# A change to a kernel

A Trainium2 kernel in raw Bass. Each change is traced through the code before it is run; then its result is given, and at the end why.

## The inputs

From the reference program:

~~~python
kernel_name = 'mk_gnn_preln_d4_gnn_r32_425d8b'
~~~

The reference program's inputs, by name, type and shape:

~~~text
x: float32 [50000, 64]
src: int32 [50000]
dst: int32 [50000]
edge_attr_8: float32 [50000, 8]
L1_gnn_pp_W: float32 [64, 64]
L1_gnn_pp_b: float32 [64]
L1_gnn_pi_W1: float32 [128, 64]
L1_gnn_pi_b1: float32 [64]
L1_gnn_pi_W2: float32 [64, 512]
L1_gnn_ii_W: float32 [64, 64]
L1_gnn_ii_b: float32 [64]
L2_gnn_W0: float32 [64, 64]
L2_gnn_eps0: float32 []
L2_gnn_W1: float32 [64, 64]
L2_gnn_eps1: float32 []
L2_gnn_Wm: float32 [64, 64]
L3_gnn_W1: float32 [128, 64]
L3_gnn_b1: float32 [64]
L3_gnn_W2: float32 [128, 64]
L3_gnn_b2: float32 [64]
~~~

## The kernel

This version passes the check below. Parts that the changes do not touch are left out, as marked.

~~~python
import concourse.bass as bass
from concourse import mybir
from contextlib import ExitStack
P = 128
NODES = 50000
EDGES = 50000
D = 64
COLS = 392
NPAD = P * COLS
BCOLS = 4
BLOCKS = COLS // BCOLS
BW = BCOLS * P
ETILES = 392
EPAD = P * ETILES
TILES = ETILES + BLOCKS
SLOTS = P * TILES
BASIS = 8
FS = 3 + BASIS
FD = 2
U = 14
HU = U // 2
CC = 8
CHUNKS = COLS // CC
CE = CC * D
# ... lines 25 to 27 left out
EPS = 1e-5
CONST_COLS = 128 + 2 * 98
W_NAMES = ["pp", "w1a", "w1b", "g0", "g1", "gm", "s1a", "s1x", "s2a", "s2x"]
def build_program(nc, x_in, src_in, dst_in, attr_in, consts32, consts16, weights, w2t, iiw,
# ... lines 32 to 34 left out
    ALU, ACT, AX = mybir.AluOpType, mybir.ActivationFunctionType, mybir.AxisListType
# ... lines 36 to 45 left out
    with ExitStack() as ctx:
        def sb(name, shape, dt=f32):
            return ctx.enter_context(nc.sbuf_tensor(name, shape, dt))
        def sem(name):
            return ctx.enter_context(nc.semaphore(name))
        acc = sb("acc", [P, COLS * D])
# ... lines 52 to 61 stand in the diff
        own_s = sb("own_s", [P, TILES], i32)
# ... lines 63 to 69 stand in the diff
        pre_inc, pre_exc = c32[0:BLOCKS, P:P + 98], c32[0:BLOCKS, P + 98:P + 196]
        lower16, ones16 = mats16[:, 0:P], mats16[:, P:2 * P]
        W = {n: w_sb[:, i * P:(i + 1) * P] for i, n in enumerate(W_NAMES)}
        b_pi1, b_ii, b_s1, b_s2 = (vecs[:, i * D:(i + 1) * D] for i in range(4))
        b_pp, ep0, ep1 = (vecs[:, 4 * D + i:4 * D + i + 1] for i in range(3))
        phase_end = sem("phase_end")
        const_in, edges_in, filled = sem("const_in"), sem("edges_in"), sem("filled")
        dve_step = sem("dve_step")
        deg_oh, deg_mm = sem("deg_oh"), sem("deg_mm")
        pe_prep, dve_prep, act_prep = sem("pe_prep"), sem("dve_prep"), sem("act_prep")
        rk_oh = [sem(f"rk_oh{s}") for s in range(2)]
        rk_mm = [sem(f"rk_mm{s}") for s in range(2)]
        rk_row = [sem(f"rk_row{s}") for s in range(2)]
        rk_pay = [sem(f"rk_pay{s}") for s in range(2)]
        rk_cum = [sem(f"rk_cum{s}") for s in range(2)]
        rk_dve = sem("rk_dve")
        sent = [[sem(f"sent{s}{u}") for u in range(G4)] for s in range(2)]
        issuing = sem("issuing")
# ... lines 88 to 101 stand in the diff
        acc_used, cleared = sem("acc_used"), sem("cleared")
        centered, squared, var_ready, root_ready = (
            sem(n) for n in ("centered", "squared", "var_ready", "root_ready"))
        x_ready, turned, turned_sb, multiplied = (sem(n) for n in ("x_ready", "turned", "turned_sb", "multiplied"))
        pp_done, p1_ready = sem("pp_done"), sem("p1_ready")
# ... lines 107 to 112 left out
        def wait_past(e, s, v):
            if isinstance(v, int) and v <= 0:
                return
            e.wait_ge(s, v)
# ... lines 117 to 124 left out
        nf, q_p, r_m, q_b, rem_b, t1 = (scratch(E2) for _ in range(6))
# ... lines 126 to 168 left out
        def prep_vector(e):
            steps = [0]
            def step(ins):
                steps[0] += 1
# ... lines 173 to 179 stand in the diff
            v.memset(row128[0:1, :], 128.0)
# ... lines 181 to 186 stand in the diff
            def divmod_(a, n, q, r):
                step(v.tensor_scalar(t1, a, 1.0 / n, None, ALU.mult))
                step(v.tensor_copy(ti, t1))
                step(v.tensor_copy(q, ti))
                step(v.scalar_tensor_tensor(r, q, -float(n), a, ALU.mult, ALU.add))
                for op, bound, sign in ((ALU.is_lt, 0.0, -1.0), (ALU.is_ge, float(n), 1.0)):
                    step(v.tensor_scalar(t1, r, bound, sign, op, ALU.mult))
# ... lines 194 to 226 left out
            v.tensor_copy(tl_w[0:BLOCKS, :].rearrange("b (s p) -> b s p", s=2),
                          tl[0:BLOCKS, :].unsqueeze(2).to_broadcast([BLOCKS, 2, P])).then_inc(dve_prep, 1)
# ... lines 229 to 231 left out
            for s in range(2):
                ins = v.tensor_scalar(cmp16[0:BLOCKS, s * TILES:(s + 1) * TILES], iota16[0:BLOCKS, 0:TILES],
                                      end_t[0:BLOCKS, s:s + 1], None, ALU.is_ge)
            ins.then_inc(dve_prep, 1)
            e.wait_ge(pe_prep, 3)
            for s in range(2):
                ins = v.tensor_scalar(block_at[0:1, s, :].rearrange("p (k u) -> p k u", u=8)[:, :, 0:HU],
                                      PS[0:1, 2560 + 512 * s:2560 + 512 * s + TILES].rearrange("p (k u) -> p k u", u=HU),
                                      float(BLOCKS - 1), float(BCOLS * D), ALU.min, ALU.mult)
            step(ins)
            step(v.tensor_tensor(t1[:, 0:COLS], deg[:, 0:COLS], deg[:, COLS:], ALU.add))
            v.tensor_scalar(t1[:, COLS:], t1[:, 0:COLS], 1.0, None, ALU.max).then_inc(dve_prep, 1)
            e.wait_ge(act_prep, 1)
            step(v.reciprocal(dinv[:, :], nf[:, 0:COLS]))
            step(v.tensor_scalar(t1[:, 0:COLS], t1[:, 0:COLS], 1.0, None, ALU.is_ge))
            step(v.tensor_tensor(dinv[:, :], dinv[:, :], t1[:, 0:COLS], ALU.mult))
# ... lines 248 to 254 stand in the diff
                ins.then_inc(rk_dve, 1)
                e.wait_ge(rk_dve, before + n[0])
            def group(g, before):
                n[0] = 0
# ... lines 259 to 263 left out
                for s in range(2):
# ... lines 265 to 269 left out
                    v.tensor_tensor(cum[s], cum[s], csum[s], ALU.add).then_inc(rk_cum[s], 1)
# ... lines 271 to 304 left out
        def prep_tensor(e):
            mm = nc.tensor.matmul
# ... lines 307 to 319 left out
            for s in range(2):
                ins = mm(PS[0:BLOCKS, 1024 + s:1025 + s], degb[:, s * BLOCKS:(s + 1) * BLOCKS], ones32,
                         start=True, stop=True)
            ins.then_inc(pe_prep, 1)
            e.wait_ge(dve_prep, 3)
            for s in range(2):
                mm(PS[0:BLOCKS, 1536 + s:1537 + s], pre_inc, tl[0:BLOCKS, s:s + 1], start=True, stop=True)
                ins = mm(PS[:, 2048 + s * BLOCKS:2048 + (s + 1) * BLOCKS], tl_w[0:BLOCKS, s * P:(s + 1) * P],
                         pre_exc, start=True, stop=True)
            ins.then_inc(pe_prep, 1)
            e.wait_ge(dve_prep, 4)
            for s in range(2):
                ins = mm(PS[:, 2560 + 512 * s:2560 + 512 * s + TILES], ones16[0:BLOCKS, :],
# ... lines 333 to 339 stand in the diff
                for s in range(2):
                    ps = PS[:, 512 * s:512 * s + G4 * BLOCKS]
                    ps3 = ps.rearrange("p (u b) -> p u b", u=G4)
                    e.wait_ge(rk_oh[s], g + 1)
                    wait_past(e, rk_cum[s], g)
                    mm(ps, lower16, oh_b[s], start=True, stop=False, skip_group_check=True)
# ... lines 346 to 357 left out
        def prep_gpsimd(e):
            e.wait_ge(filled, 32)
            def group(g):
                for s in range(2):
                    e.wait_ge(rk_row[s], g + 1)
                    e.wait_ge(rk_pay[s], g + 1)
                    e.sem_inc(issuing, 1)
# ... lines 365 to 379 left out
        def ring(n, dt=f32):
            nonlocal wp
            words = n // 2 if dt in (f16, bf16) else n
            wp += words
            a = work[:, wp - words:wp]
# ... lines 385 to 391 stand in the diff
        rows2 = [ring(HU * D) for _ in range(2)]
# ... lines 393 to 403 stand in the diff
                self.table, self.idx, self.key, self.side, self.table2 = table, idx, key, side, table2
                self.t0, self.h0 = k * TILES, k * HALVES
                self.g0 = plain * LOOPS * 16 * HU
                self.s0 = plain * HALVES
        def sums(par):
            return PS[:, 512 * par:512 * par + BCOLS * D]
        def tile_sum(e, q, t, par, part3):
            e.wait_ge(onehot_ready, q.t0 + t + 1)
            wait_past(e, added, q.t0 + t - 1)
            for j in range(BCOLS):
                for k in range(3):
                    ins = nc.tensor.matmul(sums(par)[:, j * D:(j + 1) * D], onehot[par][:, j * P:(j + 1) * P],
                                           part3[:, k * D:(k + 1) * D], start=(k == 0), stop=(k == 2))
            ins.then_inc(sum_ready, 1)
        def make_onehot(e, q, t, par):
            wait_past(e, sum_ready, q.t0 + t - 1)
            nc.vector.tensor_scalar(onehot[par], iota_w, q.key[:, ds(t, 1)], None,
                                    ALU.is_equal).then_inc(onehot_ready, 1)
        def add_tile(e, q, t, par, where):
            e.wait_ge(sum_ready, q.t0 + t + 1)
            wait_past(e, added, q.t0 + t)
            a = acc[:, ds(where, BCOLS * D)]
            nc.vector.tensor_tensor(a, a, sums(par), ALU.add).then_inc(added, 1)
        def load_blocks(e, q, half, regs):
            e.load(regs, block_at[0:1, q.side, ds(half * 8, 8)])
            return [e.snap(r, min_val=0, max_val=(BLOCKS - 1) * BCOLS * D) for r in regs[0:HU]]
        def pass_gpsimd(e, q):
            def body(i):
                for h in range(2):
# ... lines 433 to 450 stand in the diff
        def pass_scalar(e, q):
            def stage_half(half, h):
                e.copy(stage[h][:, 0:HU], q.idx[:, ds(half * HU, HU)]).then_inc(staged, 1)
            def split(i, h, stages):
                half = 2 * i + h
                hi, mid, lo = (parts[h].rearrange("p (u k d) -> p u k d", k=3, d=D)[:, :, k, :] for k in range(3))
                r = rows[h].rearrange("p (u d) -> p u d", d=D)
                e.wait_ge(got[h], q.g0 + 16 * HU * (i + 1))
                wait_past(e, sum_ready, q.t0 + (half - 1) * HU)
                e.copy(hi, r).then_inc(part_hi, 1)
                if stages:
                    stage_half(half + 2, h)
                e.wait_ge(part_r1, q.s0 + half + 1)
                e.copy(mid, r).then_inc(part_mid, 1)
                e.wait_ge(part_r2, q.s0 + half + 1)
                e.copy(lo, r).then_inc(parts_ready, 1)
# ... lines 467 to 485 left out
        def pass_vector(e, q, regs):
            def rest(half, h, k):
                got_part, signal = ((part_hi, part_r1), (part_mid, part_r2))[k]
                r = rows[h].rearrange("p (u d) -> p u d", d=D)
                part = parts[h].rearrange("p (u k d) -> p u k d", k=3, d=D)[:, :, k, :]
                e.wait_ge(got_part, q.s0 + half + 1)
                nc.vector.tensor_tensor(r, r, part, ALU.subtract).then_inc(signal, 1)
            def half_step(half, h, splits, last=False):
                at = load_blocks(e, q, half - 1, regs)
                for u in range(HU):
                    t, par = (half - 1) * HU + u, (h + 1 + u) % 2
                    if not (last and u == HU - 1):
                        make_onehot(e, q, t + 1, 1 - par)
                    add_tile(e, q, t, par, at[u])
                    if splits and u in (0, 2):
                        rest(half, h, u // 2)
            rest(0, 0, 0)
            rest(0, 0, 1)
            make_onehot(e, q, 0, 0)
            half_step(1, 1, True)
            with e.Fori(1, LOOPS) as i:
# ... lines 507 to 634 stand in the diff
            return work[:, k * CE:(k + 1) * CE]
        def two(k):
            return [buf(k), buf(k + 1)]
        def c3(a):
            return a.rearrange("p (c d) -> p c d", d=D)
# ... lines 640 to 644 left out
        O1, O2, O3 = two(6), two(8), two(10)
        XIN, XT = two(12), two(14)
        CEN, SQ, TMP = buf(16), buf(17), buf(18)
        P1T = two(2)
        TURNED = PS[:, 0:CE]
        MULT = [[PS[:, 1024 * (h + 1) + 512 * k:1024 * (h + 1) + 512 * k + CE] for k in range(2)] for h in range(2)]
        PP = PS[:, 512:512 + CE]
        mean, var, rstd, root = (st[:, k, :] for k in range(4))
# ... lines 653 to 668 left out
        def exists(n):
            return not isinstance(n, int) or 0 <= n < CHUNKS
# ... lines 671 to 678 left out
        def dense_sync(e, ph):
# ... lines 680 to 691 left out
            def store2(n, h):
                e.wait_ge(v2_done, ph.m0 + n + 1)
                e.wait_ge(e_done, ph.m0 + n + 1)
                for a, t in zip((O2, O3), ph.out2):
                    e.dma_start(chunk_of(per_partition(t), n), a[h]).then_inc(stored2[h], 16)
            def step(n, h, j):
                if exists(n + 3):
                    load1(n + 3, 1 - h, j)
                if exists(n + 2) and ph.out1:
                    store1(n + 2, h)
                if exists(n + 1) and ph.in2:
                    load2(n + 1, 1 - h, j)
                if exists(n) and ph.out2:
                    store2(n, h)
            over_chunks(e, step)
            for h in range(2):
# ... lines 708 to 710 left out
                if ph.out2:
                    e.wait_ge(stored2[h], ph.s2[h] + 16 * len(ph.out2) * n)
        def dense_gpsimd(e, ph):
            if not ph.uses_acc or ph.k == LAST:
                return
# ... lines 716 to 737 stand in the diff
                    if ph.out1:
# ... lines 739 to 763 stand in the diff
        def finish(e, ph, n):
# ... lines 765 to 816 stand in the diff
            v.tensor_scalar(XIN[h], TMP, 0.0, None, ALU.max).then_inc(x_ready, 1)
# ... lines 818 to 824 stand in the diff
            link(v.tensor_tensor(c3(O1[h]), c3(TMP), feat(b_s2), ALU.add))
            finish(e, ph, n)
        def dense_tensor(e, ph, weights_of):
            mm = nc.tensor.matmul
            def turn(n, h):
                e.wait_ge(x_ready, ph.m0 + n + 1)
                wait_past(e, turned_sb, ph.m0 + n)
                for g in range(PAIRS):
                    ins = nc.tensor.transpose(TURNED[:, g * P:(g + 1) * P], XIN[h][:, g * P:(g + 1) * P], ident)
                ins.then_inc(turned, 1)
            def multiply(n, h, src, w):
                wait_past(e, v2_done, ph.m0 + n - 1)
                wait_past(e, e_done, ph.m0 + n - 1)
                for g in range(PAIRS):
                    for k, name in enumerate(w):
                        ins = mm(MULT[h][k][:, g * P:(g + 1) * P], src[:, g * P:(g + 1) * P], W[name],
                                 start=True, stop=True)
                ins.then_inc(multiplied, 1)
            def step(n, h, j):
                if ph.k == 2:
                    if exists(n):
                        e.wait_ge(turned_sb, ph.m0 + n + 1)
                        wait_past(e, p1_ready, n)
                        mm(PP, W["pp"], XT[h], start=True, stop=True).then_inc(pp_done, 1)
                    if exists(n + 1):
                        turn(n + 1, 1 - h)
                    if exists(n):
                        e.wait_ge(p1_ready, n + 1)
                        multiply(n, h, P1T[h], weights_of)
                    return
                if exists(n + 1):
                    turn(n + 1, 1 - h)
                if exists(n):
                    e.wait_ge(turned_sb, ph.m0 + n + 1)
                    multiply(n, h, XT[h], weights_of)
            over_chunks(e, step)
        def dense_scalar(e, ph, evacuate):
            def norm_part(n):
# ... lines 863 to 869 stand in the diff
                e.copy(XT[h], TURNED).then_inc(turned_sb, 1)
            def step(n, h, j):
                if exists(n + 1) and ph.prods:
                    copy_turned(n + 1, 1 - h)
                if ph.k == 2 and exists(n):
                    e.wait_ge(pp_done, n + 1)
                    wait_past(e, multiplied, ph.m0 + n - 1)
                    e.activation(P1T[h], PP, ACT.Tanh, bias=b_pp).then_inc(p1_ready, 1)
                if exists(n + 2) and ph.norm:
                    norm_part(n + 2)
                if exists(n) and ph.prods:
                    e.wait_ge(multiplied, ph.m0 + n + 1)
                    wait_past(e, stored2[h], ph.s2[h] + 16 * len(ph.out2) * j)
                    evacuate(e, n, h)
            if ph.prods or ph.norm:
                over_chunks(e, step)
        def evac(which, out_bufs):
            def run(e, n, h):
                e.copy(out_bufs[h], MULT[h][which]).then_inc(e_done, 1)
# ... lines 889 to 918 left out
        def _(e):
# ... lines 920 to 927 left out
        def _(e):
# ... lines 929 to 937 left out
        def _(e):
# ... lines 939 to 947 left out
        def _(e):
# ... lines 949 to 958 left out
        def _(e):
            regs = [e.alloc_register(f"block_at_{u}") for u in range(8)]
# ... lines 961 to 968 left out
def kernel(**inputs):
# ... lines 970 to 974 left out
    def pair(w):
# ... lines 976 to 979 left out
    def rows(v):
        return np.tile(v[None, :], (P, 1))
# ... lines 982 to 995 left out
    w1, s1, s2 = a["L1_gnn_pi_W1"], a["L3_gnn_W1"], a["L3_gnn_W2"]
    blocks = {"pp": a["L1_gnn_pp_W"], "w1a": w1[:D], "w1b": w1[D:], "g0": a["L2_gnn_W0"].T,
              "gm": a["L2_gnn_Wm"].T, "g1": a["L2_gnn_W1"].T, "s1x": s1[:D], "s1a": s1[D:],
              "s2x": s2[:D], "s2a": s2[D:]}
    vectors = np.concatenate(
        [rows(a["L1_gnn_pi_b1"]), rows(a["L1_gnn_ii_b"]), rows(a["L3_gnn_b1"]), rows(a["L3_gnn_b2"]),
         np.tile(a["L1_gnn_pp_b"], 2)[:, None], np.tile(a["L2_gnn_eps0"].reshape(1, 1), (P, 1)),
         np.tile(a["L2_gnn_eps1"].reshape(1, 1), (P, 1)), np.zeros((P, 1), f)], 1)
    arrays = {
# ... lines 1005 to 1011 stand in the diff
    arrays = {f"in_{n}": np.ascontiguousarray(v) for n, v in arrays.items()}
    args = [nc.dram_tensor(n, v.shape, mybir.dt.from_np(v.dtype), kind="ExternalInput").ap()
            for n, v in arrays.items()]
    args.append(nc.dram_tensor("out", (NPAD, D), mybir.dt.float32, kind="ExternalOutput").ap())
# ... lines 1016 to 1018 left out
~~~

## The check

Each version is built for the chip and then run in the instruction-level simulator with its race detector on. The run must end, and the outputs must be finite and agree with the reference within bounds. A version can fail by a data race, a semaphore race, a deadlock, NaN or inf, wrong values, a read of memory that it has not written, or a refusal by the build. The simulator fills memory that was never written with NaN and refuses most reads of bytes that still belong to an earlier tile. The race detector takes semaphore waits and drains, with what follows from them, as order. Queue order serves between TensorE's matmuls and transposes, except in the row-tile case below; on another engine it does not order a compute instruction's write after an earlier compute instruction's read, whatever the distance. It also counts as data races, when nothing orders them, two engines on one PSUM bank and 32-partition quadrant, reads included; two matmuls from different row tiles of one tiling mode into one bank and quadrant; and two Pool instructions in which different Q7 cores both read or both write the same 16 partitions, the cores being counted from each operand's start partition. A wait on an engine's compute instruction covers its earlier compute instructions. Most reads of SBUF or PSUM bytes last written under another tensor's name are refused, padding included.

## Change 1, to the kernel above

~~~diff
--- before.py
+++ after.py
@@ -52,10 +52,11 @@
         work = sb("work", [P, 19 * CE])
         iota16 = sb("iota16", [P, 512], f16)
         mats16 = sb("mats16", [P, 2 * P], f16)
+        ident16 = sb("ident16", [P, P], bf16)
         c32 = sb("c32", [P, CONST_COLS])
         w_sb = sb("w_sb", [P, len(W_NAMES) * P])
-        small64 = sb("small64", [D, D + 512])
-        vmix = sb("vmix", [D, BASIS * D])
+        small64 = sb("small64", [D, D + BASIS * P])
+        vmix = sb("vmix", [P, 3, BASIS * D], bf16)
         vecs = sb("vecs", [P, 4 * D + 4])
         key_s, key_d = sb("key_s", [P, TILES]), sb("key_d", [P, TILES])
         idx_s, idx_d = sb("idx_s", [P, TILES], i32), sb("idx_d", [P, TILES], i32)
@@ -63,7 +64,8 @@
         basis = sb("basis", [P, TILES, BASIS])
         block_at = sb("block_at", [1, 2, TILES // HU * 8], i32)
         dinv, rdeg = sb("dinv", [P, COLS]), sb("rdeg", [P, COLS])
-        zero = sb("zero", [P, 1])
+        consts = sb("consts", [P, 2])
+        zero, eps_sb = consts[:, 0:1], consts[:, 1:2]
         st = sb("st", [P, 4, CC])
         PS = ctx.enter_context(nc.psum_tensor("PS", [P, 4096], f32))
         ident = c32[:, 0:P]
@@ -88,14 +90,16 @@
         tab_in = sem("tab_in")
         staged = sem("staged")
         got = [sem(f"got{h}") for h in range(2)]
-        got_tile = [sem(f"got_tile{u}") for u in range(U)]
-        got_tile2 = [sem(f"got_tile2_{u}") for u in range(U)]
+        got_ends = [sem(f"got_ends{h}") for h in range(2)]
         part_hi, part_r1, part_mid, part_r2, parts_ready = (
             sem(n) for n in ("part_hi", "part_r1", "part_mid", "part_r2", "parts_ready"))
-        msg_hi, msg_r1, msg_mid, msg_r2 = (sem(n) for n in ("msg_hi", "msg_r1", "msg_mid", "msg_r2"))
+        h_sum, h_hi, h_r1, h_mid, h_r2, h_parts = (
+            sem(n) for n in ("h_sum", "h_hi", "h_r1", "h_mid", "h_r2", "h_parts"))
+        m_high, m_hi, m_r1, m_mid, m_r2, m_parts = (
+            sem(n) for n in ("m_high", "m_hi", "m_r1", "m_mid", "m_r2", "m_parts"))
         onehot_ready, sum_ready, added = sem("onehot_ready"), sem("sum_ready"), sem("added")
-        h_ready, ht_mm, ht_ready, z_mm, z_used, pre_ready, msg_ready = (
-            sem(n) for n in ("h_ready", "ht_mm", "ht_ready", "z_mm", "z_used", "pre_ready", "msg_ready"))
+        ht_mm, ht_ready, z_mm, z_used, pre_ready = (
+            sem(n) for n in ("ht_mm", "ht_ready", "z_mm", "z_used", "pre_ready"))
         in1_loaded, in2_loaded, stored1, stored2 = (
             [sem(f"{n}_{h}") for h in range(2)] for n in ("in1_loaded", "in2_loaded", "stored1", "stored2"))
         v1_step, v1_done, v2_done, e_done = (sem(n) for n in ("v1_step", "v1_done", "v2_done", "e_done"))
@@ -173,7 +177,8 @@
                 ins.then_inc(dve_step, 1)
                 e.wait_ge(dve_step, steps[0])
             v = nc.vector
-            v.memset(zero[:, :], 0.0)
+            v.memset(zero, 0.0)
+            v.memset(eps_sb, D * D * EPS)
             v.memset(block_at[:, :, :], 0)
             v.memset(fill, -1.0).then_inc(dve_prep, 1)
             v.memset(ones32, 1.0)
@@ -181,6 +186,7 @@
             for s in range(2):
                 v.memset(cum[s], 0.0)
             e.wait_ge(const_in, 16 * 7)
+            v.tensor_copy(ident16[:, :], ident)
             step(v.tensor_scalar(vecs[:, 4 * D + 1:4 * D + 3], vecs[:, 4 * D + 1:4 * D + 3], 1.0, None, ALU.add))
             e.wait_ge(edges_in, 48)
             step(v.tensor_copy(nf, ed_i))
@@ -248,7 +254,14 @@
             step(v.tensor_scalar(rdeg[:, :], deg[:, 0:COLS], 1.0, None, ALU.max))
             step(v.reciprocal(rdeg[:, :], rdeg[:, :]))
             e.wait_ge(pe_prep, 4)
-            step(v.tensor_copy(vmix[:, :], PS[0:D, 3584:4096]))
+            vm = t1[:, 0:BASIS * D]
+            step(v.tensor_copy(vm, PS[:, 3584:4096]))
+            step(v.tensor_copy(vmix[:, 0, :], vm))
+            step(v.tensor_tensor(vm, vm, vmix[:, 0, :], ALU.subtract))
+            step(v.tensor_copy(vmix[:, 1, :], vm))
+            step(v.tensor_tensor(vm, vm, vmix[:, 1, :], ALU.subtract))
+            v.tensor_copy(vmix[0:D, 2, :], vm[0:D, :])
+            step(v.tensor_copy(vmix[D:, 2, :], vmix[D:, 0, :]))
             n = [0]
             def link(ins, before):
                 n[0] += 1
@@ -333,7 +346,7 @@
                          cmp16[0:BLOCKS, s * TILES:(s + 1) * TILES], start=True, stop=True)
             ins.then_inc(pe_prep, 1)
             for b in range(BASIS):
-                ins = mm(PS[0:D, 3584 + b * D:3584 + (b + 1) * D], small64[:, D + b * D:D + (b + 1) * D],
+                ins = mm(PS[:, 3584 + b * D:3584 + (b + 1) * D], small64[:, D + b * P:D + (b + 1) * P],
                          small64[:, 0:D], start=True, stop=True)
             ins.then_inc(pe_prep, 1)
             def group(g):
@@ -385,7 +398,6 @@
             return a if dt == f32 else a.bitcast(dt)
         HALVES = TILES // HU
         LOOPS = TILES // U
-        LAG = 7
         stage = [ring(HU + 1, i32) for _ in range(2)]
         stage2 = [ring(HU + 1, i32) for _ in range(2)]
         rows = [ring(HU * D) for _ in range(2)]
@@ -393,11 +405,13 @@
         parts = [ring(HU * 3 * D, bf16) for _ in range(2)]
         onehot = [ring(BW, bf16) for _ in range(2)]
         iota_w = iota16[:, 0:BW]
-        h_r = [ring(D) for _ in range(2)]
-        ht_r = [ring(P) for _ in range(2)]
+        hparts = [ring(HU * 3 * D, bf16) for _ in range(2)]
+        mparts = parts
+        ht_r = [ring(2 * P, bf16) for _ in range(2)]
         zb_r = [ring((BASIS + 1) * D) for _ in range(2)]
-        pre_r = [ring(D) for _ in range(2)]
-        msg_r = [ring(D) for _ in range(HU)]
+        pre_r = [ring(HU * D) for _ in range(2)]
+        HT = [PS[:, 1024 + 512 * k:1024 + 512 * k + P].bitcast(bf16) for k in range(2)]
+        Z = [PS[:, 2048 + 512 * k:2560 + 512 * k] for k in range(2)]
         assert max(wo, wp) <= 19 * CE
         class Pass:
             def __init__(self, table, idx, key, side, k, plain, table2=None):
@@ -433,18 +447,18 @@
                     e.wait_ge(staged, q.h0 + 2 * i + h + 1)
                     if q.table2 is None:
                         wait_past(e, parts_ready, q.s0 + 2 * i + h - 1)
+                    else:
+                        wait_past(e, h_parts, 2 * i + h - 1)
                     e.sem_inc(issuing, 1)
                     for u in range(HU):
                         if q.table2 is not None:
-                            wait_past(e, h_ready, (i - 1) * U + h * HU + u + 1)
-                            e.sem_inc(issuing, 1)
                             e.indirect_dma_start(out=rows2[h][:, u * D:(u + 1) * D], out_offset=None, in_=q.table2,
                                                  in_offset=bass.IndirectOffsetOnAxis(
-                                                     ap=stage2[h][:, u:u + 1], axis=0)).then_inc(got_tile2[h * HU + u], 16)
+                                                     ap=stage2[h][:, u:u + 1], axis=0)).then_inc(got_ends[h], 16)
                         e.indirect_dma_start(out=rows[h][:, u * D:(u + 1) * D], out_offset=None, in_=q.table,
                                              in_offset=bass.IndirectOffsetOnAxis(
                                                  ap=stage[h][:, u:u + 1], axis=0)).then_inc(
-                            got[h] if q.table2 is None else got_tile[h * HU + u], 16)
+                            got[h] if q.table2 is None else got_ends[h], 16)
             body(0)
             with e.Fori(1, LOOPS) as i:
                 body(i)
@@ -507,128 +521,151 @@
                 half_step(2 * i, 0, True)
                 half_step(2 * i + 1, 1, True)
             half_step(HALVES, 0, False, last=True)
+        STEPS = HALVES + 3
+        def there(half):
+            return not isinstance(half, int) or 0 <= half < HALVES
+        def over_steps(e, step):
+            for k in range(4):
+                step(k, k % 2)
+            with e.Fori(2, HALVES // 2 - 1) as i:
+                step(2 * i, 0)
+                step(2 * i + 1, 1)
+            for k in range(HALVES - 2, STEPS):
+                step(k, k % 2)
+        def next_tile(k, h, u):
+            t = (k - 1) * HU + u + 1
+            if isinstance(t, int) and not 0 <= t < TILES:
+                return None
+            return (t, 1 - h, u + 1) if u + 1 < HU else (t, h, 0)
+        def in_parts(a):
+            return a.rearrange("p (u k d) -> p u k d", k=3, d=D)
+        def in_tiles(a):
+            return a.rearrange("p (u d) -> p u d", d=D)
         def edge_tensor(e, q):
             mm = nc.tensor.matmul
-            def turn(t, par):
-                e.wait_ge(h_ready, t + 1)
+            def turn(t, par, slot, u):
+                if isinstance(t, int) or u == 0:
+                    e.wait_ge(h_parts, t // HU + 1 if isinstance(t, int) else q.half_now)
                 wait_past(e, ht_ready, t - 1)
-                mm(PS[0:D, 1024 + 512 * par:1024 + 512 * par + P], h_r[par], ident,
-                   start=True, stop=True).then_inc(ht_mm, 1)
+                three = in_parts(hparts[slot])[:, u, :, :]
+                for k, pair in enumerate((three[:, 0:2, :], three[:, 0:3:2, :])):
+                    ins = nc.tensor.transpose(HT[par][:, k * P:(k + 1) * P], pair, ident16[:, :])
+                ins.then_inc(ht_mm, 1)
             def mix(t, par):
                 e.wait_ge(ht_ready, t + 1)
                 wait_past(e, z_used, t - 1)
-                mm(PS[:, 2048 + 512 * par:2560 + 512 * par], ht_r[par][0:D, :], vmix[:, :],
-                   start=True, stop=True).then_inc(z_mm, 1)
-            def scatter(t, par, slot):
-                e.wait_ge(msg_ready, t + 1)
-                tile_sum(e, q, t, par, msg_part[slot])
-            def body(i):
-                for u in range(U):
-                    t = i * U + u
-                    early = t if isinstance(t, int) else LAG
-                    turn(t, u % 2)
-                    if early >= 1:
-                        mix(t - 1, (u - 1) % 2)
-                    if early >= 5:
-                        scatter(t - 5, (u - 5) % 2, (u - 5) % HU)
-            body(0)
-            with e.Fori(1, LOOPS) as i:
-                body(i)
-            mix(TILES - 1, (TILES - 1) % 2)
-            for t in range(TILES - 5, TILES):
-                scatter(t, t % 2, t % HU)
-        msg_part = [parts[0][:, k * 3 * D:(k + 1) * 3 * D] for k in range(HU)]
+                for k in range(3):
+                    ins = mm(Z[par], ht_r[par][:, (k // 2) * P:(k // 2 + 1) * P], vmix[:, k, :],
+                             start=(k == 0), stop=(k == 2))
+                ins.then_inc(z_mm, 1)
+            def step(k, h):
+                if there(k - 3):
+                    e.wait_ge(m_parts, k - 2)
+                for u in range(HU):
+                    par = (h + 1 + u) % 2
+                    nxt = next_tile(k, h, u)
+                    if nxt and there(k if u + 1 == HU else k - 1):
+                        q.half_now = k + 1
+                        turn(nxt[0], 1 - par, nxt[1], nxt[2])
+                    if there(k - 1):
+                        mix((k - 1) * HU + u, par)
+                    if there(k - 3):
+                        tile_sum(e, q, (k - 3) * HU + u, par, mparts[1 - h][:, u * 3 * D:(u + 1) * 3 * D])
+            over_steps(e, step)
         def edge_scalar(e, q):
             def stage_half(half, h):
-                wait_past(e, h_ready, (half - 1) * HU)
                 e.copy(stage2[h][:, 0:HU], own_s[:, ds(half * HU, HU)])
                 e.copy(stage[h][:, 0:HU], q.idx[:, ds(half * HU, HU)]).then_inc(staged, 1)
             def turn_out(t, par):
                 e.wait_ge(ht_mm, t + 1)
                 wait_past(e, z_mm, t - 1)
-                e.copy(ht_r[par][0:D, :], PS[0:D, 1024 + 512 * par:1024 + 512 * par + P]).then_inc(ht_ready, 1)
-            def message(t, par, slot):
-                e.wait_ge(pre_ready, t + 1)
-                wait_past(e, sum_ready, q.t0 + t - HU + 1)
-                e.activation(msg_r[slot], pre_r[par], ACT.Tanh)
-                e.activation(msg_part[slot][:, 0:D], pre_r[par], ACT.Tanh).then_inc(msg_hi, 1)
-            def next_part(t, slot, k, ready, signal):
-                e.wait_ge(ready, t + 1)
-                e.copy(msg_part[slot][:, k * D:(k + 1) * D], msg_r[slot]).then_inc(signal, 1)
-            def late(t, u):
-                first, last = (t, t) if isinstance(t, int) else (LAG, 0)
-                if 2 <= first and last - 2 < TILES:
-                    message(t - 2, u % 2, (u - 2) % HU)
-                if 3 <= first and last - 3 < TILES:
-                    next_part(t - 3, (u - 3) % HU, 1, msg_r1, msg_mid)
-                if 4 <= first and last - 4 < TILES:
-                    next_part(t - 4, (u - 4) % HU, 2, msg_r2, msg_ready)
-            def body(i, last):
-                for u in range(U):
-                    turn_out(i * U + u, u % 2)
-                    late(i * U + u, u)
-                    if u == 0 and not (isinstance(i, int) and i == 0):
-                        stage_half(2 * i + 1, 1)
-                    if u == HU and not last:
-                        stage_half(2 * i + 2, 0)
+                e.copy(ht_r[par], HT[par]).then_inc(ht_ready, 1)
+            def ends_part(half, slot, k):
+                ready, signal = ((h_sum, h_hi), (h_r1, h_mid), (h_r2, h_parts))[k]
+                e.wait_ge(ready, half + 1)
+                if k == 0:
+                    wait_past(e, ht_mm, (half - 1) * HU)
+                e.copy(in_parts(hparts[slot])[:, :, k, :], in_tiles(rows[slot])).then_inc(signal, 1)
+                if k == 0 and there(half + 2) and not (isinstance(half, int) and half + 2 >= HALVES):
+                    stage_half(half + 2, slot)
+            def message_part(half, slot, k):
+                ready, signal = ((None, m_hi), (m_r1, m_mid), (m_r2, m_parts))[k]
+                part, pre = in_parts(mparts[slot])[:, :, k, :], in_tiles(pre_r[slot])
+                if k == 0:
+                    e.wait_ge(pre_ready, (half + 1) * HU)
+                    wait_past(e, sum_ready, q.t0 + (half - 1) * HU)
+                    e.activation(part, pre, ACT.Tanh).then_inc(m_high, 1)
+                    e.wait_ge(m_high, half + 1)
+                    e.activation(pre, pre, ACT.Tanh).then_inc(m_hi, 1)
+                else:
+                    e.wait_ge(ready, half + 1)
+                    e.copy(part, pre).then_inc(signal, 1)
+            def step(k, h):
+                for u in range(HU):
+                    nxt = next_tile(k, h, u)
+                    if nxt and there(k if u + 1 == HU else k - 1):
+                        turn_out(nxt[0], (h + u) % 2)
+                    if u in (0, 2, 4) and there(k - 2):
+                        message_part(k - 2, h, u // 2)
+                    if u in (1, 3, 5) and there(k):
+                        ends_part(k, h, u // 2)
             stage_half(0, 0)
             stage_half(1, 1)
-            body(0, False)
-            with e.Fori(1, LOOPS - 1) as i:
-                body(i, False)
-            body(LOOPS - 1, True)
-            for t in range(TILES, TILES + 4):
-                late(t, t)
+            over_steps(e, step)
         def edge_vector(e, q, regs):
             v = nc.vector
             for s in range(2):
                 v.tensor_copy(zb_r[s][:, BASIS * D:], b_ii)
-            def ends(t, u, i):
-                e.wait_ge(got_tile[u], 16 * (i + 1))
-                e.wait_ge(got_tile2[u], 16 * (i + 1))
-                wait_past(e, ht_mm, t - 1)
-                r = slice((u % HU) * D, (u % HU + 1) * D)
-                v.tensor_tensor(h_r[u % 2], rows[u // HU][:, r], rows2[u // HU][:, r], ALU.add).then_inc(h_ready, 1)
-            def weigh(t, par):
+            def weigh(t, par, slot, u, half):
                 e.wait_ge(z_mm, t + 1)
                 v.tensor_tensor(zb_r[par][:, 0:BASIS * D].rearrange("p (b c) -> p b c", b=BASIS),
-                                PS[:, 2048 + 512 * par:2560 + 512 * par].rearrange("p (b c) -> p b c", b=BASIS),
+                                Z[par].rearrange("p (b c) -> p b c", b=BASIS),
                                 basis[:, ds(t, 1), :].rearrange("p o b -> p (o b)").unsqueeze(2).to_broadcast([P, BASIS, D]),
                                 ALU.mult).then_inc(z_used, 1)
                 e.wait_ge(z_used, t + 1)
-                wait_past(e, msg_hi, t - 1)
-                v.tensor_reduce(pre_r[par], zb_r[par].rearrange("p (b c) -> p c b", c=D), AX.X,
-                                ALU.add).then_inc(pre_ready, 1)
-            def rest(t, slot, k, ready, signal):
-                e.wait_ge(ready, t + 1)
-                v.tensor_tensor(msg_r[slot], msg_r[slot], msg_part[slot][:, k * D:(k + 1) * D],
-                                ALU.subtract).then_inc(signal, 1)
-            def late(t, u, where):
-                first, last = (t, t) if isinstance(t, int) else (LAG, 0)
-                if 2 <= first and last - 2 < TILES:
-                    weigh(t - 2, u % 2)
-                if 3 <= first and last - 3 < TILES:
-                    rest(t - 3, (u - 3) % HU, 0, msg_hi, msg_r1)
-                if 4 <= first and last - 4 < TILES:
-                    rest(t - 4, (u - 4) % HU, 1, msg_mid, msg_r2)
-                if 5 <= first and last - 5 < TILES:
-                    make_onehot(e, q, t - 5, (u - 5) % 2)
-                if LAG <= first:
-                    add_tile(e, q, t - LAG, (u - LAG) % 2, where)
-            def half_step(i, h):
-                half = 2 * i + h
-                at = None if isinstance(half, int) and half == 0 else load_blocks(e, q, half - 1, regs)
-                for u in range(h * HU, (h + 1) * HU):
-                    ends(i * U + u, u, i)
-                    late(i * U + u, u, at and at[u % HU])
-            half_step(0, 0)
-            half_step(0, 1)
-            with e.Fori(1, LOOPS) as i:
-                half_step(i, 0)
-                half_step(i, 1)
-            at = load_blocks(e, q, HALVES - 1, regs)
-            for u in range(LAG):
-                late(TILES + u, TILES + u, at[u])
+                if u == 0:
+                    wait_past(e, m_parts, half - 1)
+                v.tensor_reduce(pre_r[slot][:, u * D:(u + 1) * D], zb_r[par].rearrange("p (b c) -> p c b", c=D),
+                                AX.X, ALU.add).then_inc(pre_ready, 1)
+            def ends(half, slot, i):
+                e.wait_ge(got_ends[slot], 16 * 2 * HU * (i + 1))
+                v.tensor_tensor(rows[slot], rows[slot], rows2[slot], ALU.add).then_inc(h_sum, 1)
+            def rest(half, a, three, k, ready, signal):
+                e.wait_ge(ready, half + 1)
+                v.tensor_tensor(in_tiles(a), in_tiles(a), in_parts(three)[:, :, k, :], ALU.subtract).then_inc(signal, 1)
+            def step(k, h):
+                i = k // 2 if isinstance(k, int) else q.i
+                at = load_blocks(e, q, k - 3, regs) if there(k - 3) else None
+                for u in range(HU):
+                    par, t = (h + 1 + u) % 2, (k - 3) * HU + u
+                    if there(k - 1):
+                        weigh((k - 1) * HU + u, par, 1 - h, u, k - 1)
+                    if there(k - 3):
+                        if u + 1 < HU or there(k - 2) and not (isinstance(k, int) and k - 2 >= HALVES):
+                            make_onehot(e, q, t + 1, 1 - par)
+                        add_tile(e, q, t, par, at[u])
+                    elif k == 2 and u == HU - 1:
+                        make_onehot(e, q, 0, 0)
+                    if there(k) and not (isinstance(k, int) and k >= HALVES):
+                        if u == 0:
+                            ends(k, h, i)
+                        if u == 2:
+                            rest(k, rows[h], hparts[h], 0, h_hi, h_r1)
+                        if u == 4:
+                            rest(k, rows[h], hparts[h], 1, h_mid, h_r2)
+                    if there(k - 2):
+                        if u == 1:
+                            rest(k - 2, pre_r[h], mparts[h], 0, m_hi, m_r1)
+                        if u == 3:
+                            rest(k - 2, pre_r[h], mparts[h], 1, m_mid, m_r2)
+            for k in range(4):
+                step(k, k % 2)
+            with e.Fori(2, HALVES // 2 - 1) as i:
+                q.i = i
+                step(2 * i, 0)
+                step(2 * i + 1, 1)
+            for k in range(HALVES - 2, STEPS):
+                step(k, k % 2)
         def chunk_of(a, n):
             return a[:, ds(n * CE, CE)]
         def buf(k):
@@ -716,22 +753,29 @@
             def step(n, h, j):
                 if exists(n):
                     e.wait_ge(acc_used, ph.acc0 + n + 1)
-                    e.tensor_copy(chunk_of(acc, n), zero[:, 0:1].to_broadcast([P, CE])).then_inc(cleared, 1)
+                    e.tensor_copy(chunk_of(acc, n), zero.to_broadcast([P, CE])).then_inc(cleared, 1)
             over_chunks(e, step)
         def dense_vector(e, ph, v1, v2):
             v = nc.vector
             per_chunk = []
-            def run_v1(n, h):
+            def run_v1(n, h, meanwhile):
                 count = [0]
                 before = link_base[0] + (per_chunk[0] * n if per_chunk else 0)
                 def link(ins):
                     count[0] += 1
                     ins.then_inc(v1_step, 1)
                     e.wait_ge(v1_step, before + count[0])
-                v1(e, ph, v, n, h, link)
+                v1(e, ph, v, n, h, link, meanwhile)
                 per_chunk.append(count[0])
                 assert len(set(per_chunk)) == 1
             def step(n, h, j):
+                def outputs():
+                    if exists(n) and ph.prods:
+                        if ph.in2:
+                            e.wait_ge(in2_loaded[h], ph.l2[h] + 16 * len(ph.in2) * (j + 1))
+                        wait_past(e, stored2[h], ph.s2[h] + 16 * len(ph.out2) * j)
+                        e.wait_ge(multiplied, ph.m0 + n + 1)
+                        v2(e, ph, v, n, h)
                 if exists(n + 2):
                     j1 = j + 1
                     e.wait_ge(in1_loaded[h], ph.l1[h] + 16 * len(ph.in1) * (j1 + 1))
@@ -739,25 +783,22 @@
                         wait_past(e, stored1[h], ph.s1[h] + 16 * len(ph.out1) * j1)
                     if ph.prods:
                         wait_past(e, turned, ph.m0 + n + 1)
-                    run_v1(n + 2, h)
-                if exists(n) and ph.prods:
-                    if ph.in2:
-                        e.wait_ge(in2_loaded[h], ph.l2[h] + 16 * len(ph.in2) * (j + 1))
-                    wait_past(e, stored2[h], ph.s2[h] + 16 * len(ph.out2) * j)
-                    e.wait_ge(multiplied, ph.m0 + n + 1)
-                    v2(e, ph, v, n, h)
+                    run_v1(n + 2, h, outputs if ph.norm else lambda: None)
+                    if not ph.norm:
+                        outputs()
+                else:
+                    outputs()
             over_chunks(e, step)
             link_base[0] += per_chunk[0] * CHUNKS
         link_base = [0]
         def bc(a):
             return a.unsqueeze(2).to_broadcast([P, CC, D])
-        def normalise(e, ph, v, n, link, src, dst):
+        def normalise(e, ph, v, n, link, src, dst, meanwhile):
             link(v.tensor_reduce(mean, c3(src), AX.X, ALU.add))
-            link(v.tensor_scalar(mean, mean, 1.0 / D, None, ALU.mult))
-            v.tensor_tensor(c3(CEN), c3(src), bc(mean), ALU.subtract).then_inc(centered, 1)
+            v.scalar_tensor_tensor(c3(CEN), c3(src), float(D), bc(mean), ALU.mult, ALU.subtract).then_inc(centered, 1)
+            meanwhile()
             e.wait_ge(squared, ph.ln0 + n + 1)
-            link(v.tensor_reduce(var, c3(SQ), AX.X, ALU.add))
-            v.tensor_scalar(var, var, 1.0 / D, EPS, ALU.mult, ALU.add).then_inc(var_ready, 1)
+            v.tensor_reduce(var, c3(SQ), AX.X, ALU.add).then_inc(var_ready, 1)
             e.wait_ge(root_ready, ph.ln0 + n + 1)
             link(v.reciprocal(rstd, root))
             return v.scalar_tensor_tensor(c3(dst), c3(CEN), 0.0, bc(rstd), ALU.max, ALU.mult)
@@ -765,52 +806,52 @@
             if ph.prods:
                 e.wait_ge(x_ready, ph.m0 + n + 1)
             e.sem_inc(v1_done, 1)
-        def p0_v1(e, ph, v, n, h, link):
+        def p0_v1(e, ph, v, n, h, link, meanwhile):
             x = A0[h]
-            link(normalise(e, ph, v, n, link, x, TMP))
+            link(normalise(e, ph, v, n, link, x, TMP, meanwhile))
             link(v.tensor_tensor(c3(O1[h]), c3(TMP), per_node(dinv, n), ALU.mult))
             link(v.scalar_tensor_tensor(O2[h], TMP, 1.0 / 3.0, x, ALU.mult, ALU.add))
             finish(e, ph, n)
-        def p1_v1(e, ph, v, n, h, link):
+        def p1_v1(e, ph, v, n, h, link, meanwhile):
             v.tensor_tensor(c3(TMP), c3(chunk_of(acc, n)), per_node(dinv, n), ALU.mult).then_inc(acc_used, 1)
             e.wait_ge(acc_used, ph.acc0 + n + 1)
             link(v.tensor_tensor(c3(O1[h]), c3(TMP), per_node(dinv, n), ALU.mult))
             link(v.scalar_tensor_tensor(O2[h], TMP, 1.0 / 3.0, A0[h], ALU.mult, ALU.add))
             finish(e, ph, n)
-        def p2_v1(e, ph, v, n, h, link):
+        def p2_v1(e, ph, v, n, h, link, meanwhile):
             v.tensor_tensor(c3(TMP), c3(chunk_of(acc, n)), per_node(dinv, n), ALU.mult).then_inc(acc_used, 1)
             e.wait_ge(acc_used, ph.acc0 + n + 1)
             link(v.scalar_tensor_tensor(TMP, TMP, 1.0 / 3.0, A0[h], ALU.mult, ALU.add))
-            normalise(e, ph, v, n, link, TMP, XIN[h]).then_inc(x_ready, 1)
+            normalise(e, ph, v, n, link, TMP, XIN[h], meanwhile).then_inc(x_ready, 1)
             e.wait_ge(x_ready, ph.m0 + n + 1)
             link(v.tensor_tensor(O1[h], TMP, XIN[h], ALU.add))
             finish(e, ph, n)
         def p2_v2(e, ph, v, n, h):
             v.tensor_tensor(c3(O2[h]), c3(MULT[h][0]), feat(b_pi1), ALU.add).then_inc(v2_done, 1)
-        def p3_v1(e, ph, v, n, h, link):
+        def p3_v1(e, ph, v, n, h, link, meanwhile):
             v.tensor_tensor(O1[h], chunk_of(acc, n), A0[h], ALU.add).then_inc(acc_used, 1)
             e.wait_ge(acc_used, ph.acc0 + n + 1)
-            normalise(e, ph, v, n, link, O1[h], XIN[h]).then_inc(x_ready, 1)
+            normalise(e, ph, v, n, link, O1[h], XIN[h], meanwhile).then_inc(x_ready, 1)
             finish(e, ph, n)
         def p3_v2(e, ph, v, n, h):
             v.tensor_copy(O2[h], MULT[h][0]).then_inc(v2_done, 1)
-        def p4_v1(e, ph, v, n, h, link):
+        def p4_v1(e, ph, v, n, h, link, meanwhile):
             v.scalar_tensor_tensor(TMP, A0[h], ep0, chunk_of(acc, n), ALU.mult, ALU.add).then_inc(acc_used, 1)
             e.wait_ge(acc_used, ph.acc0 + n + 1)
             v.tensor_scalar(XIN[h], TMP, 0.0, None, ALU.max).then_inc(x_ready, 1)
             finish(e, ph, n)
         def p4_v2(e, ph, v, n, h):
             v.scalar_tensor_tensor(O3[h], MULT[h][1], 0.5, B0[h], ALU.mult, ALU.add).then_inc(v2_done, 1)
-        def p5_v1(e, ph, v, n, h, link):
+        def p5_v1(e, ph, v, n, h, link, meanwhile):
             v.scalar_tensor_tensor(TMP, A0[h], ep1, chunk_of(acc, n), ALU.mult, ALU.add).then_inc(acc_used, 1)
             e.wait_ge(acc_used, ph.acc0 + n + 1)
             link(v.tensor_scalar(TMP, TMP, 0.0, 0.5, ALU.max, ALU.mult))
             link(v.tensor_tensor(O1[h], TMP, A1[h], ALU.add))
-            normalise(e, ph, v, n, link, O1[h], XIN[h]).then_inc(x_ready, 1)
+            normalise(e, ph, v, n, link, O1[h], XIN[h], meanwhile).then_inc(x_ready, 1)
             finish(e, ph, n)
         def p5_v2(e, ph, v, n, h):
             v.tensor_tensor(c3(O3[h]), c3(MULT[h][1]), feat(b_s1), ALU.add).then_inc(v2_done, 1)
-        def p6_v1(e, ph, v, n, h, link):
+        def p6_v1(e, ph, v, n, h, link, meanwhile):
             v.tensor_tensor(c3(TMP), c3(chunk_of(acc, n)), per_node(rdeg, n), ALU.mult).then_inc(acc_used, 1)
             e.wait_ge(acc_used, ph.acc0 + n + 1)
             link(v.tensor_tensor(TMP, TMP, A0[h], ALU.add))
@@ -818,7 +859,7 @@
             finish(e, ph, n)
         def p6_v2(e, ph, v, n, h):
             v.tensor_tensor(O3[h], MULT[h][1], B0[h], ALU.add).then_inc(v2_done, 1)
-        def p7_v1(e, ph, v, n, h, link):
+        def p7_v1(e, ph, v, n, h, link, meanwhile):
             v.tensor_tensor(c3(TMP), c3(chunk_of(acc, n)), per_node(rdeg, n), ALU.mult).then_inc(acc_used, 1)
             e.wait_ge(acc_used, ph.acc0 + n + 1)
             link(v.tensor_tensor(TMP, TMP, A0[h], ALU.add))
@@ -863,7 +904,7 @@
                 e.wait_ge(centered, ph.ln0 + n + 1)
                 e.activation(SQ, CEN, ACT.Square).then_inc(squared, 1)
                 e.wait_ge(var_ready, ph.ln0 + n + 1)
-                e.activation(root, var, ACT.Sqrt).then_inc(root_ready, 1)
+                e.activation(root, var, ACT.Sqrt, scale=1.0 / D, bias=eps_sb).then_inc(root_ready, 1)
             def copy_turned(n, h):
                 e.wait_ge(turned, ph.m0 + n + 1)
                 wait_past(e, pp_done if ph.k == 2 else multiplied, (0 if ph.k == 2 else ph.m0) + n - 1)
@@ -1005,7 +1046,8 @@
         "x": x, "src": edge_list(a["src"]), "dst": edge_list(a["dst"]),
         "attr": attr.reshape(P, ETILES * BASIS), "consts32": consts32, "consts16": consts16,
         "weights": np.concatenate([pair(blocks[n]) for n in W_NAMES], 1),
-        "w2t": a["L1_gnn_pi_W2"].reshape(D, D, BASIS).transpose(1, 2, 0).reshape(D, BASIS * D),
+        "w2t": np.tile(a["L1_gnn_pi_W2"].reshape(D, D, BASIS).transpose(1, 2, 0)[:, :, None, :],
+                       (1, 1, 2, 1)).reshape(D, BASIS * P),
         "iiw": a["L1_gnn_ii_W"], "vectors": vectors,
     }
     nc = bacc.Bacc("TRN2", target_bir_lowering=False, num_devices=1)
~~~

### Trace

1. Hunks in order.
   - Buffers: `ident16` is new, `small64` grows to D+1024 columns, `vmix` becomes [P,3,512] bf16, and `consts` holds `zero` and `eps_sb`.
   - Semaphores: `got_ends`, `h_*` and `m_*` replace the per-tile ones.
   - Prep: eps memset, `ident16` copy, a three-part split of `vmix`, and 128-row matmuls into bank 7.
   - Rings: `hparts`, `ht_r`, `pre_r`, with `HT` in banks 2,3 and `Z` in banks 4,5.
   - `pass_gpsimd` waits on `h_parts`. The edge pass is rewritten as a pipeline of 73 steps.
   - Dense: `meanwhile` moves v2 inside v1, and the norm is scaled by D.
   - Host: `w2t` is duplicated.

2. Space. The ring words are 16+16+896+896+1344+512+1344+256+1152+896 = 7328, below 9728. Tensors per partition total about 189 KB against roughly 208 KiB usable. The space holds.

3. Who writes `vmix`? `w2t` has 64 rows of [8,2,64], so each stationary slice of 128 columns carries W twice. Rows 0-63 and 64-127 of bank 7 therefore both hold W. `vm` is 512 words of `t1`, whose ScalarE reader was awaited by `act_prep`. Each split op is stepped. The unstepped copy to `vmix[0:D, 2, :]` is covered by the step after it. The result is k=0 Whi, k=1 Wmid, k=2 [Wlo; Whi]. `ident16` is copied after `const_in`, and the next `step` covers it.

4. Mix algebra. `HT` gets [hi;mid] and [hi;lo] transposed. Indices k//2 = 0,0,1 give (hi+mid)Whi + (hi+mid)Wmid + hi·Wlo + lo·Whi. Only tiny terms are dropped. The transpose writes bf16 from bf16, in runs of 128 elements starting on 4-byte boundaries; the Trainium skill's PSUM page says each element then lands at its own address. The stationary operand `three[:, 0:3:2, :]` has partition steps in dim 0 only and two free dims, 128 columns in all.

5. Ranges. TILES=490, HALVES=70, STEPS=73. Python steps are 0..3, the loop i=2..33 gives 4..67, then 68..72.
   - k=0: only u=6 has a tile, t=0, par 0 on both PE (1-par) and ScalarE ((h+u)%2).
   - k=1: turns 1..7 and mixes 0..6.
   - k=4: par for S=7+u is (1+u)%2, which matches.
   - k=70: turns 484..489, and u=6 gives 490, hence None.
   - k=71: sums half 68. k=72: sums half 69 and its last onehot is skipped.
   - Staging: 0, 1, then half+2 for halves 0..67, 70 in all. Onehot 0 is made at k=2, u=6, and read at k=3 with par 0.

6. Gathers. Each half has 14 DMAs, 224 counts. Half k waits `16 * 2 * HU * (i + 1)` with i=k//2: half 0 waits 224, half 2 waits 448. Can half 2's counts meet half 0's wait? Pool waits `h_parts` ≥ 1 for half 2, which follows `h_sum` of half 0, which follows that wait. Stage buffers are overwritten only after `h_sum` ≥ half+1, when all index reads have finished. `rows2` is read by the same `ends`, so it is safe too.

7. `hparts` reuse. `wait_past(e, ht_mm, (half - 1) * HU)` for half 2 needs 7 turns, all of half 0. `turn` at u=0 of a half waits `h_parts` for it; at k=4, half 3 had its wait at k=3, u=6. `HT` reuse has `ht_ready` ≥ t-1, `ht_r` has `z_mm` ≥ t-1, and `Z` has `z_used` ≥ t-1. Each par sits in its own bank, so PE and its reader do not share one.

8. Does the product of tile T overwrite `zb_r[par]` while the reduce of T-2 still reads it? The old waits on `msg_hi` are gone, and VectorE queue order alone does not serve. Between them `weigh(T-1)` does `e.wait_ge(z_used, t + 1)` on its product, issued after the reduce of T-2. A wait on an engine's compute instruction covers its earlier compute instructions, so the read is finished. The bias columns of `zb_r` are covered by the first `z_used` wait.

9. `pre_r` and `mparts`. Weighing half k-1 waits `m_parts` ≥ k-2, so half k-3 in that slot is finished. `message_part` writes part 0, waits `m_high`, then applies Tanh in place, so the write follows the earlier read. Each residual subtraction waits for the copy it follows and the next copy waits for the subtraction. `mparts[h]` of half k-2 waits for sums through half k-4. PE reads half k-3 after `m_parts` ≥ k-2.

10. Deadlock in the edge pass, middle step k=10. PE needs `m_parts` ≥ 8, given by ScalarE at step 9, u=4. That needs VectorE's u=3 subtraction of step 9 and PE turns up to u=4 of step 9, none from step 10. Within step 10, `h_sum` (V u=0), `h_hi` (S u=1), `h_r1` (V u=2), `h_mid` (S u=3), `h_r2` (V u=4), `h_parts` (S u=5) and turn (PE u=6) run forward. The m chain is S0,V1,S2,V3,S4. PE sum S needs the onehot made one u earlier. Pool for half 10 needs `h_parts` ≥ 9, from step 8. No cycle appears.

11. Deadlock in dense. VectorE now waits `multiplied` for n inside v1(n+2), before `var_ready`. ScalarE's `norm_part(n+2)` blocks on `var_ready` ahead of `evacuate(n)`. PE's multiply(n) needs `turned_sb` n (step n-1) and `e_done`, `v2_done` of n-2, not evacuate(n). In phase 2 it needs `p1_ready` n, which ScalarE issues before `norm_part`. Sync: load2(n) comes in its step n-1 after any store1(n+1), whose v1 ended in VectorE step n-1, and store2(n-2) needs only outputs of n-2. It runs forward.

12. Norm values. CEN = D·x − Σx, the sum of squares carries D², and root = sqrt(sum/D + D²·eps) = D·std. The D cancels in CEN·(1/root). The reduce of `SQ` carries `var_ready` itself, and `mean` is linked before use. v2 touches O2/O3 and MULT, not CEN, SQ, TMP or `st`. `meanwhile` calls no `link`, so per-chunk counts stay equal. `zero` as a slice still holds 0.

13. Weighing. No fault was met. The riskiest new access is the rewrite of `zb_r[par]` with the old per-tile waits gone, and `e.wait_ge(z_used, t + 1)` of the tile between closes it. What remains is whether the builder takes the two-run stationary operand of the transpose, plus the left-out lines. The forecast is a pass.

Verdict before the run: it passes the check (chance of passing: 81 in 100).

### Result

The version was refused by the build.

~~~text
AssertionError: matmul: the stationary operand (lhsT) lowers to [[19456, 128], [128, 2], [1, 64]], which must be a [K, M] pattern with exactly one free dimension (got 3 dims including the partition dim); slice or rearrange lhsT so its free dims merge (the compiler back end: "RHS AP can only have one free dimension")
  line 574, in edge_tensor: over_steps(e, step)
  line 529, in over_steps: step(k, k % 2)
  line 569, in step: turn(nxt[0], 1 - par, nxt[1], nxt[2])
  line 552, in turn: ins = nc.tensor.transpose(HT[par][:, k * P:(k + 1) * P], pair, ident16[:, :])
~~~

## Trying a fix

The message refuses the second transpose in `turn`. Its stationary operand is `three[:, 0:3:2, :]`: 19456 bf16 elements is the row of `work`, and hi and lo, 64 wide, stand 128 apart with mid between them. Dims [128, 2] and [1, 64] cannot merge, so two free dimensions remain where one is allowed. Step 4 counted both and missed that limit. The changed line `for k, pair in enumerate(...)` sets the fault off. The first pair, [64, 2] and [1, 64], merges to [1, 128]. A repair must make both pairs contiguous. Storing each `hparts` tile as mid, hi, lo does so with the existing buffer: `0:2` is [mid; hi] and `1:3` is [hi; lo]. No other printed stationary operand has two runs.

~~~diff
--- before.py
+++ after.py
@@ -549,5 +549,5 @@
                 wait_past(e, ht_ready, t - 1)
                 three = in_parts(hparts[slot])[:, u, :, :]
-                for k, pair in enumerate((three[:, 0:2, :], three[:, 0:3:2, :])):
+                for k, pair in enumerate((three[:, 0:2, :], three[:, 1:3, :])):
                     ins = nc.tensor.transpose(HT[par][:, k * P:(k + 1) * P], pair, ident16[:, :])
                 ins.then_inc(ht_mm, 1)
@@ -586,5 +586,5 @@
                 if k == 0:
                     wait_past(e, ht_mm, (half - 1) * HU)
-                e.copy(in_parts(hparts[slot])[:, :, k, :], in_tiles(rows[slot])).then_inc(signal, 1)
+                e.copy(in_parts(hparts[slot])[:, :, (1, 0, 2)[k], :], in_tiles(rows[slot])).then_inc(signal, 1)
                 if k == 0 and there(half + 2) and not (isinstance(half, int) and half + 2 >= HALVES):
                     stage_half(half + 2, slot)
@@ -651,7 +651,7 @@
                             ends(k, h, i)
                         if u == 2:
-                            rest(k, rows[h], hparts[h], 0, h_hi, h_r1)
+                            rest(k, rows[h], hparts[h], 1, h_hi, h_r1)
                         if u == 4:
-                            rest(k, rows[h], hparts[h], 1, h_mid, h_r2)
+                            rest(k, rows[h], hparts[h], 0, h_mid, h_r2)
                     if there(k - 2):
                         if u == 1:
~~~

Both stationary operands become 128 contiguous columns. `vmix` slices 0 and 1 hold the same weights in both row halves, so [mid; hi] gives the sum that [hi; mid] gave; [hi; lo] still meets [Wlo; Whi]. The two subtractions follow their parts to slots 1 and 0, while `mparts` keeps its order. Counts and space are unchanged. The risk is a later fault that the refusal hid, in the pipeline or the left-out lines; a pass is likelier. Chance of passing: 80 in 100.

The patched version passed the check.

The run confirms that the builder takes both pairs and that the check passes; the patched version was not run on a chip. The patch cures the fault for the check. No overlap and no part of the change is given up. The four edited lines ran only together, so none is proven alone. By the algebra, the order lo, hi, mid would also serve, with `1:3` taken as the first pair, `0:2` as the second, the two subtractions pointed at the new slots and the halves of `vmix` slice 2 exchanged; that was not run. The try's "must make both pairs contiguous" is stricter than the message, which asks only that each stationary operand have one free dimension.

## Why change 1 failed

The message gives the deciding rule: the stationary side of a matmul is a [K, M] pattern with exactly one free dimension, and `nc.tensor.transpose` passes its data there. Before the change, `turn` fed one `h_r[par]` buffer at a time, a single run of `D` columns, so no parts had to be picked from a packed tile.

On a chip. The build refuses this version, so no program exists and nothing reaches a chip.

The trace in hindsight. Step 4 went wrong. It quoted `three[:, 0:3:2, :]`, noted "two free dims, 128 columns in all", and closed on the partition step and the element count. That assumed any free pattern of the right length is legal for the stationary side. The operand meets the rule of the Trainium skill's SBUF page that its partitions come from dim 0 alone; the limit on the free dims is a separate condition. The other stationary slices in the printed lines gave a warning: `XIN[h][:, g * P:(g + 1) * P]` and `onehot[par][:, j * P:(j + 1) * P]` are single runs. Working out the strides of both pairs would have shown that only the second fails to merge.

Step 13 named the operand as a remaining doubt, yet ranked the reuse of `zb_r` as the riskiest access and forecast a pass. The recounted figures of steps 2, 5 and 6 hold: 7328 ring words, 73 steps, 224 counts per half. The patched version leaves the `zb_r` and dense lines as they were and passes, which agrees with steps 8 and 11.

To carry over. When a change feeds a matmul or transpose a new stationary slice, write out its [step, count] pairs and check that the free dims merge into one; a slice that skips a packed part more than one column wide, as `0:3:2` does here, leaves two.
